# TensorEngine accumulation rolled into a four-trip loop with register-addressed operands, one four-bank PSUM tensor, weighted turn counts and rearranged weight and odd-chunk waits

A Trainium2 kernel in raw Bass, reviewed for correctness before it was run.

## The reference

~~~python
import numpy as np
import jax
import jax.numpy as jnp
def _softmax(x, axis=-1):
    return jax.nn.softmax(x, axis=axis)
def _gelu(x):
    return jax.nn.gelu(x, approximate=True)
def _silu(x):
    return jax.nn.silu(x)
def _sigmoid(x):
    return jax.nn.sigmoid(x)
def _layernorm(x, axis=-1, eps=1e-05):
    m = jnp.mean(x, axis=axis, keepdims=True)
    v = jnp.var(x, axis=axis, keepdims=True)
    return (x - m) / jnp.sqrt(v + eps)
def _scatter_add(tgt, idx, src, axis=0):
    return tgt.at[idx].add(src)
def _segment_sum(src, seg, n):
    return jax.ops.segment_sum(src, seg, n)
kernel_name = 'mk_rec_standalone_d1_rec_r8_546657'
def setup_inputs(seed: int=0):
    np.random.seed(seed)
    _w = jnp.asarray
    def _rec_inputs():
        import jax
        import jax.numpy as jnp
        _rk = jax.random.key(seed)
        r_x = jax.random.randint(jax.random.fold_in(_rk, 1), (512, 6250), 0, 2, jnp.int32)
        return r_x
    r_x = _rec_inputs()
    def _L0_rec_setup():
        import jax, jax.numpy as jnp
        import numpy as np
        B, VOCAB, F = (512, 6250, 64)
        key = jax.random.key(seed)
        k1, k2 = jax.random.split(key, 2)
        x = jax.random.randint(k1, (B, VOCAB), 0, 2, dtype=jnp.int32)
        V = jax.random.normal(k2, (VOCAB, F), dtype=jnp.float32) * 0.05
        bias = jnp.zeros((VOCAB, 1), dtype=jnp.float32)
        g_bias = jnp.zeros((), dtype=jnp.float32)
        return {'x': x, 'V': V, 'bias': bias, 'g_bias': g_bias}
    _L0_rec_all = _L0_rec_setup()
    _L0_rec_in = {k: v for k, v in _L0_rec_all.items() if k in ('V', 'bias', 'g_bias')}
    del _L0_rec_all
    return {'r_x': r_x, 'L0_rec_V': _L0_rec_in['V'], 'L0_rec_bias': _L0_rec_in['bias'], 'L0_rec_g_bias': _L0_rec_in['g_bias']}
def reference(r_x, L0_rec_V, L0_rec_bias, L0_rec_g_bias):
    import jax
    import jax.numpy as jnp
    def _L0_rec_ref(x, V, bias, g_bias):
        import jax, jax.numpy as jnp
        import numpy as np
        B, VOCAB, F = (512, 6250, 64)
        xf = x.astype(V.dtype)
        xv = xf @ V
        sum_sq = jnp.sum(xv * xv, axis=-1)
        sq_sum = xf @ jnp.sum(V * V, axis=-1)
        second_order = 0.5 * (sum_sq - sq_sum)
        linear = g_bias + xf @ bias
        return linear + second_order[:, None]
    y = _L0_rec_ref(r_x, L0_rec_V, L0_rec_bias, L0_rec_g_bias)
    return y
_drawn_inputs = setup_inputs
def setup_inputs(seed=0):
    import zlib
    import numpy as np
    out = dict(_drawn_inputs(seed))
    spreads = {'L0_rec_bias': (0.0, 0.1)}
    factors = {}
    for name, (base, spread) in spreads.items():
        noise = np.random.default_rng([zlib.crc32(name.encode()), seed]).standard_normal(out[name].shape)
        drawn = base * np.exp(spread * noise) if base else spread * noise
        out[name] = jnp.asarray(drawn.astype(out[name].dtype))
    for name, factor in factors.items():
        out[name] = (out[name] * factor).astype(out[name].dtype)
    return out
~~~

## The kernel before

This version passed the check below.

~~~python
import concourse.bass as bass
from concourse import mybir
from contextlib import ExitStack
def factorization_machine(nc, x, V, bias, g_bias, out):
    fp32 = mybir.dt.float32
    bf16 = mybir.dt.bfloat16
    fp8 = mybir.dt.float8e4
    i32 = mybir.dt.int32
    u32 = mybir.dt.uint32
    ALU = mybir.AluOpType
    ACT = mybir.ActivationFunctionType
    AX = mybir.AxisListType
    B, K = x.shape
    F = V.shape[1]
    P = 128
    S = 32
    QUAD = 4
    W = QUAD * S
    NQ = P // S
    T = B // P
    GT = P // S
    G = B // S
    NC = -(-K // P)
    ND = NC // QUAD
    Q = NC * S
    QW = Q // QUAD
    OVER = NQ * Q - K
    START = [i * Q for i in range(NQ - 1)] + [K - Q]
    assert NC == QUAD * ND + 1 and OVER < S and T == QUAD
    E = F + 1
    PARTS = 3
    STRIDE = F + 2
    TOP_BITS = 0xC0C0C0C0
    PAIR = 2
    J = PAIR * QUAD
    W2 = PAIR * W
    NS = ND // PAIR
    HALF = ND // 2
    PIECES = [(t, 0, ND) for t in range(T - 2)] + [(T - 2, 0, HALF), (T - 2, HALF, ND), (T - 1, 0, 6), (T - 1, 6, 10), (T - 1, 10, ND)]
    FIRST_PIECE = list(range(T - 1)) + [T]
    TURNS = []
    for k, (t, d0, d1) in enumerate(PIECES):
        cuts = [0, 1, 3] if (t, d0) == (T - 1, 0) else list(range(d0 // PAIR, d1 // PAIR, 3)) + [d1 // PAIR]
        for s, end in zip(cuts, cuts[1:]):
            TURNS += [(k, t, s, end, [h]) for h in range(PAIR)]
    LAST_TURN = [max(u for u, turn in enumerate(TURNS) if turn[1] == t) for t in range(T)]
    ODD_BEHIND = LAST_TURN[:T - 1] + [LAST_TURN[T - 2] + 4]
    V_LOADS = [(0, 4), (4, 8), (8, 12)]
    CHECKS = [(t, 0, ND, [t]) for t in range(T - 2)] + [(T - 2, 0, HALF, [T - 2]), (T - 2, HALF, ND, [T - 1]), (T - 1, 0, 6, [T]), (T - 1, 10, ND, [T + 2])]
    CHECKED = sum(W * (d1 - d0) + (S if d0 == 0 else 0) for _, d0, d1, _ in CHECKS)
    NP = ND // 2
    NL = len(V_LOADS)
    def chunks(d0, d1):
        return QUAD * d0, QUAD * d1 + (d1 == ND)
    ctx = ExitStack()
    with ctx:
        def sb(name, shape, dt):
            return ctx.enter_context(nc.sbuf_tensor(name, shape, dt))
        def ps(name, shape):
            return ctx.enter_context(nc.psum_tensor(name, shape, fp32))
        def sem(name):
            return ctx.enter_context(nc.semaphore(name))
        x_all = sb("x_all", [P, G * Q], i32)
        x_words = x_all[:, 0:G * QW].bitcast(u32).rearrange("p (t g w) -> p t g w", t=T, g=GT)
        x_turned = x_all[:, G * QW:G * QW + T * ND * P].bitcast(u32).rearrange("p (t d b) -> p t d b", t=T, d=ND)
        x_in = x_all[:, :].rearrange("p (g l) -> p g l", g=G)
        odd_cast = sb("odd_cast", [P, T, GT, S], bf16)
        odd_turned = sb("odd_turned", [P, T, GT, S], bf16)
        v_in = sb("v_in", [P, NC, F], fp32)
        v_rest = sb("v_rest", [P, NC, F], fp32)
        v_sq = sb("v_sq", [P, NC, F], fp32)
        wall = sb("wall", [P, NC, PARTS, STRIDE], bf16)
        bias_in = sb("bias_in", [P, W2], fp32)
        bias_turned = sb("bias_turned", [P, J, S], fp32)
        bias_odd = sb("bias_odd", [P, S], fp32)
        w_sum = sb("w_sum", [P, NC], fp32)
        w_all = sb("w_all", [P, NC], fp32)
        w_rest = sb("w_rest", [P, NC], fp32)
        ones = sb("ones", [P, P], fp32)
        g_in = sb("g_in", [1, PARTS, E], fp32)
        table_in = sb("table_in", [P, 1], fp32)
        xv = sb("xv", [P, T, E], fp32)
        xv_sq = sb("xv_sq", [P, F], fp32)
        y_sb = sb("y_sb", [P, T], fp32)
        seen = sb("seen", [P, GT * S * PAIR], u32)
        seen_any = sb("seen_any", [P, 1], fp32)
        minus_half = sb("minus_half", [P, 1], fp32)
        from_half = sb("from_half", [P, len(CHECKS)], fp32)
        general = sb("general", [1, 1], i32)
        scratch = v_sq[:, :, :].rearrange("p n f -> p (n f)")
        gen_float = scratch[:, 0:B].rearrange("p (g c) -> p g c", g=G)
        gen_turned = scratch[:, B:2 * B]
        gen_weights = scratch[:, 2 * B:2 * B + E]
        gen_sum = scratch[:, 3 * B:3 * B + T * E]
        squares = scratch.bitcast(bf16).rearrange("p (g l) -> p g l", g=GT)
        xv_ps = [ps(f"xv_ps{t}", [P, PARTS, E]) for t in range(T)]
        foreign_ps = ps("foreign_ps", [1, 1])
        gen_ps = ps("gen_ps", [P, T * E])
        g_ps = ps("g_ps", [P, 1])
        x_landed = [sem(f"x_landed{k}") for k in range(len(PIECES))]
        v_landed = [sem(f"v_landed{n}") for n in range(NL)]
        odd_landed = sem("odd_landed")
        bias_landed = sem("bias_landed")
        g_landed = sem("g_landed")
        bias_cleared = sem("bias_cleared")
        overlap_cleared = sem("overlap_cleared")
        bias_cut = sem("bias_cut")
        g_cleared = sem("g_cleared")
        consts_set = sem("consts_set")
        table_loaded = sem("table_loaded")
        bias_turned_ready = sem("bias_turned_ready")
        high_placed = sem("high_placed")
        rest_ready = sem("rest_ready")
        mid_placed = sem("mid_placed")
        low_placed = sem("low_placed")
        v_squared = sem("v_squared")
        v_summed = sem("v_summed")
        w_ready = sem("w_ready")
        w_rest_ready = sem("w_rest_ready")
        w_placed = sem("w_placed")
        odd_cast_ready = sem("odd_cast_ready")
        odd_turned_ready = sem("odd_turned_ready")
        x_turned_ready = sem("x_turned_ready")
        x_seen = sem("x_seen")
        masked = sem("masked")
        multiplied = sem("multiplied")
        xv_ready = sem("xv_ready")
        y_ready = sem("y_ready")
        seen_ready = sem("seen_ready")
        half_squared = sem("half_squared")
        foreign_summed = sem("foreign_summed")
        general_ready = sem("general_ready")
        out_done = sem("out_done")
        gen_x_landed = sem("gen_x_landed")
        gen_float_ready = sem("gen_float_ready")
        gen_turned_ready = sem("gen_turned_ready")
        gen_weights_ready = sem("gen_weights_ready")
        gen_multiplied = sem("gen_multiplied")
        gen_added = sem("gen_added")
        g_spread = sem("g_spread")
        g_added = sem("g_added")
        V_COUNT = 16 * NQ
        def load_v(queue, n, quarters):
            d0, d1 = V_LOADS[n]
            for i in quarters:
                queue.dma_start(
                    v_in[S * i:S * i + S, QUAD * d0:QUAD * d1, :].rearrange("c (s j) f -> c s (j f)", j=J),
                    V[START[i] + S + d0 * W:START[i] + S + d1 * W, :].rearrange("(s c j) f -> c s (j f)", c=S, j=J)
                ).then_inc(v_landed[n], 16)
        def load_odd(queue):
            for i in range(NQ):
                queue.dma_start(v_in[S * i:S * i + S, NC - 1, :], V[START[i]:START[i] + S, :]).then_inc(odd_landed, 16)
        def load_bias(queue):
            queue.dma_start(bias_in[0:1, W2 - S:W2], bias[0:S, :].rearrange("l o -> o l")).then_inc(bias_landed, 16)
            queue.dma_start(bias_in[1:1 + NS, :], bias[S:Q, :].rearrange("(s l) o -> s (l o)", l=W2)
                            ).then_inc(bias_landed, 16)
            for i in range(1, NQ):
                queue.dma_start(bias_in[S * i:S * i + 1 + NS, :],
                                bias[START[i] + S - W2:START[i] + Q, :].rearrange("(s l) o -> s (l o)", l=W2)
                                ).then_inc(bias_landed, 16)
        def load_x(queue, k, quarters=range(NQ)):
            t, d0, d1 = PIECES[k]
            lo, hi = (S + d0 * W if d0 else 0), S + d1 * W
            rows = x.rearrange("(g r m) l -> m r g l", r=S, m=T)[t]
            for i in quarters:
                queue.dma_start(x_words[S * i:S * i + S, t, :, lo // QUAD:hi // QUAD].bitcast(fp8),
                                rows[:, :, START[i] + lo:START[i] + hi]).then_inc(x_landed[k], 16)
        def gen_steps(loop, step):
            with loop(0, NS) as s:
                for j in range(J):
                    step(s * J + j, x_in[:, :, bass.ds(s * W2 + S, W2)].rearrange("p g (c j) -> p j g c", j=J)[:, j],
                         s * J + j)
            step(NC - 1, x_in[:, :, 0:S], NC - 1)
        def halves(words):
            return words.bitcast(bf16).rearrange("p (e h) -> p h e", h=2)[:, 1]
        def v_part(tile, n):
            a, b = chunks(2 * n, 2 * n + 2)
            return tile[:, a:b, :]
        def upper(tile, n):
            a, b = chunks(2 * n, 2 * n + 2)
            return tile[:, a:b, :].bitcast(bf16).rearrange("p n (f h) -> p h n f", h=2)[:, 1]
        def placed(n, part):
            a, b = chunks(2 * n, 2 * n + 2)
            return wall[:, a:b, part, 0:F]
        block = ctx.enter_context(nc.Block())
        @block.sync
        def _(sp):
            for n in range(NL):
                load_v(sp, n, (0, 1))
            load_odd(sp)
            sp.wait_ge(g_cleared, 1)
            sp.dma_start(g_in[:, 0, F:E], g_bias.rearrange("(a b) -> a b", b=1)).then_inc(g_landed, 16)
            y_out = out.rearrange("(p m) o -> p (m o)", m=T)
            sp.wait_ge(y_ready, T)
            sp.dma_start(y_out, y_sb[:, :]).then_inc(out_done, 16)
            sp.wait_ge(general_ready, 1)
            with sp.If(sp.value_load(general[0:1, 0:1], min_val=0, max_val=1) > 0):
                for m in range(T):
                    rows = x.rearrange("(g r m) l -> m r g l", r=S, m=T)[m]
                    for i in range(NQ):
                        sp.dma_start(x_in[S * i:S * i + S, GT * m:GT * m + GT, :],
                                     rows[:, :, START[i]:START[i] + Q]).then_inc(gen_x_landed, 16)
                sp.wait_ge(y_ready, 2 * T)
                sp.dma_start(y_out, y_sb[:, :]).then_inc(out_done, 16)
                sp.wait_ge(out_done, 32)
            sp.wait_ge(out_done, 16)
        @block.gpsimd
        def _(pool):
            def place_low(n):
                pool.wait_ge(rest_ready, n + 1)
                nc.gpsimd.tensor_tensor(placed(n, 2), v_part(v_rest, n), upper(v_rest, n), ALU.subtract
                                        ).then_inc(low_placed, 1)
            def cast_odd(t):
                pool.wait_ge(x_landed[FIRST_PIECE[t]], 16 * NQ)
                nc.gpsimd.tensor_copy(odd_cast[:, t, :, :], x_words[:, t, :, 0:S // QUAD].bitcast(fp8)).then_inc(odd_cast_ready, 1)
            load_x(pool, 0, (0,))
            pool.wait_ge(bias_cleared, 1)
            load_bias(pool)
            load_x(pool, 0, (1, 2, 3))
            place_low(0)
            place_low(1)
            load_x(pool, 1)
            place_low(2)
            place_low(3)
            load_x(pool, 2)
            place_low(4)
            place_low(5)
            cast_odd(0)
            load_x(pool, 3)
            cast_odd(1)
            load_x(pool, 4)
            load_x(pool, 5)
            load_x(pool, 6)
            cast_odd(2)
            cast_odd(3)
        @block.scalar
        def _(act):
            for n in range(NL):
                load_v(act, n, (2, 3))
            act.wait_ge(consts_set, 2)
            nc.scalar.activation(table_in[:, :], ones[:, 0:1], ACT.Square).then_inc(table_loaded, 1)
            def square_and_place_high(n):
                act.wait_ge(v_landed[n // 2], V_COUNT)
                if n == NP - 1:
                    act.wait_ge(overlap_cleared, 1)
                nc.scalar.activation(v_part(v_sq, n), v_part(v_in, n), ACT.Square).then_inc(v_squared, 1)
                nc.scalar.copy(placed(n, 0), upper(v_in, n)).then_inc(high_placed, 1)
            def place_mid(n):
                act.wait_ge(rest_ready, n + 1)
                nc.scalar.copy(placed(n, 1), upper(v_rest, n)).then_inc(mid_placed, 1)
            def place_w(n):
                a, b = chunks(*V_LOADS[n])
                act.wait_ge(w_ready, n + 1 + (n == NL - 1))
                nc.scalar.copy(wall[:, a:b, 0, F], halves(w_all[:, a:b])).then_inc(w_placed, 1)
                act.wait_ge(w_rest_ready, n + 1)
                nc.scalar.copy(wall[:, a:b, 1, F], halves(w_rest[:, a:b])).then_inc(w_placed, 1)
            def check(n):
                t, d0, d1, pieces = CHECKS[n]
                lo, hi = (S + d0 * W if d0 else 0), S + d1 * W
                for k in pieces:
                    act.wait_ge(x_landed[k], 16 * NQ)
                if n:
                    act.wait_ge(half_squared, n)
                nc.scalar.activation(squares[:, :, lo:hi], x_words[:, t, :, lo // QUAD:hi // QUAD].bitcast(fp8), ACT.Square,
                                     bias=minus_half[:, 0:1], accum_out=from_half[:, n:n + 1]).then_inc(half_squared, 1)
            for n in range(NL):
                square_and_place_high(2 * n)
                square_and_place_high(2 * n + 1)
                place_mid(2 * n)
                place_mid(2 * n + 1)
                if n == 1:
                    place_w(0)
                if n:
                    place_w(n)
            act.wait_ge(v_summed, NP)
            for n in range(len(CHECKS)):
                check(n)
            act.wait_ge(general_ready, 1)
            with act.If(act.value_load(general[0:1, 0:1], min_val=0, max_val=1) > 0):
                def step(n, entries, chunk):
                    act.wait_ge(gen_turned_ready, n + 1)
                    nc.scalar.copy(gen_float, entries).then_inc(gen_float_ready, 1)
                act.wait_ge(gen_x_landed, 16 * NQ * T)
                gen_steps(act.Fori, step)
        @block.vector
        def _(dve):
            nc.vector.memset(bias_in[:, :], 0.0).then_inc(bias_cleared, 1)
            nc.vector.memset(ones[:, :], 1.0).then_inc(consts_set, 1)
            nc.vector.memset(minus_half[:, :], -0.5).then_inc(consts_set, 1)
            nc.vector.memset(g_in[:, :, :], 0.0).then_inc(g_cleared, 1)
            def keep_rest(n):
                dve.wait_ge(v_landed[n // 2], V_COUNT)
                if n == NP - 1:
                    dve.wait_ge(overlap_cleared, 1)
                nc.vector.tensor_tensor(v_part(v_rest, n), v_part(v_in, n), upper(v_in, n), ALU.subtract
                                        ).then_inc(rest_ready, 1)
            def sum_squares(n):
                a, b = chunks(2 * n, 2 * n + 2)
                dve.wait_ge(v_squared, n + 1)
                nc.vector.tensor_reduce(w_sum[:, a:b], v_sq[:, a:b, :], AX.X, ALU.add).then_inc(v_summed, 1)
            def weigh(n):
                d0, d1 = V_LOADS[n]
                a, b = chunks(d0, d1)
                if n == 0:
                    dve.wait_ge(bias_turned_ready, 2)
                quads = slice(QUAD * d0, QUAD * d1)
                dve.wait_ge(v_summed, 2 * n + 2)
                if n == NL - 1:
                    nc.vector.scalar_tensor_tensor(w_all[:, NC - 1:NC], w_sum[:, NC - 1:NC], -0.5, bias_odd[:, 0:1],
                                                   ALU.mult, ALU.add).then_inc(w_ready, 1)
                nc.vector.scalar_tensor_tensor(w_all[:, quads].rearrange("p (s j) -> p s j", j=J),
                                               w_sum[:, quads].rearrange("p (s j) -> p s j", j=J), -0.5,
                                               bias_turned[:, :, 1 + d0 // PAIR:1 + d1 // PAIR].rearrange("p j s -> p s j"),
                                               ALU.mult, ALU.add).then_inc(w_ready, 1)
                dve.wait_ge(w_ready, n + 1 + (n == NL - 1))
                nc.vector.tensor_tensor(w_rest[:, a:b], w_all[:, a:b], halves(w_all[:, a:b]), ALU.subtract
                                        ).then_inc(w_rest_ready, 1)
                dve.wait_ge(w_rest_ready, n + 1)
                nc.vector.tensor_tensor(wall[:, a:b, 2, F], w_rest[:, a:b], halves(w_rest[:, a:b]), ALU.subtract
                                        ).then_inc(w_placed, 1)
            def part_words(t, s0, s1):
                return x_words[:, t, :, (S + s0 * W2) // QUAD:(S + s1 * W2) // QUAD]
            def turn(u):
                k, t, s0, s1, words = TURNS[u]
                dve.wait_ge(x_landed[k], 16 * NQ)
                turned = x_turned[:, t, PAIR * s0:PAIR * s1, :].rearrange("p (s d) (g r) -> p d s g r", d=PAIR, r=S)
                entries = part_words(t, s0, s1).rearrange("p g (s c d) -> p d s g c", c=S, d=PAIR)
                nc.vector.transpose(turned[:, words[0]], entries[:, words[0]]).then_inc(x_turned_ready, 1)
            def turn_odd(t):
                dve.wait_ge(odd_cast_ready, t + 1)
                nc.vector.transpose(odd_turned[:, t, :, :], odd_cast[:, t, :, :]).then_inc(odd_turned_ready, 1)
            def combine(t):
                dve.wait_ge(multiplied, t + 1)
                nc.vector.tensor_reduce(xv[:, t, :], xv_ps[t][:, :, :].rearrange("p k e -> p e k"), AX.X, ALU.add
                                        ).then_inc(xv_ready, 1)
                dve.wait_ge(xv_ready, t + 1)
                if t:
                    dve.wait_ge(y_ready, t)
                nc.vector.tensor_tensor_reduce(xv_sq[:, :], xv[:, t, 0:F], xv[:, t, 0:F], 0.5, xv[:, t, F:E],
                                               ALU.mult, ALU.add, y_sb[:, t:t + 1]).then_inc(y_ready, 1)
            last_quarter = S * (NQ - 1)
            keep_rest(0)
            keep_rest(1)
            sum_squares(0)
            sum_squares(1)
            keep_rest(2)
            keep_rest(3)
            sum_squares(2)
            sum_squares(3)
            dve.wait_ge(bias_landed, 16 * (NQ + 1))
            nc.vector.memset(bias_in[last_quarter:last_quarter + 1, W2 - S:W2 - S + OVER], 0.0
                             ).then_inc(bias_cut, 1)
            dve.wait_ge(bias_cut, 1)
            nc.vector.transpose(bias_odd[:, :], bias_in[:, W2 - S:W2]).then_inc(bias_turned_ready, 1)
            nc.vector.transpose(bias_turned[:, :, :], bias_in[:, :].rearrange("p (c j) -> p j c", j=J)
                                ).then_inc(bias_turned_ready, 1)
            weigh(0)
            weigh(1)
            dve.wait_ge(odd_landed, 16 * NQ)
            nc.vector.memset(v_in[last_quarter:last_quarter + OVER, NC - 1, :], 0.0).then_inc(overlap_cleared, 1)
            keep_rest(4)
            keep_rest(5)
            sum_squares(4)
            sum_squares(5)
            weigh(2)
            for t in range(T - 1):
                first = 4 * t
                turn(first)
                turn(first + 1)
                turn(first + 2)
                turn(first + 3)
                turn_odd(t)
                if t:
                    combine(t - 1)
            first = 4 * (T - 1)
            for u in range(first, first + 4):
                turn(u)
            turn_odd(T - 1)
            combine(T - 2)
            turn(first + 4)
            turn(first + 5)
            groups = seen[:, :].rearrange("p (g c) -> p g c", g=GT)
            nc.vector.tensor_tensor(groups, part_words(T - 1, 3, 4), part_words(T - 1, 4, 5), ALU.bitwise_or).then_inc(x_seen, 1)
            turn(first + 6)
            turn(first + 7)
            dve.wait_ge(x_seen, 1)
            nc.vector.tensor_scalar(seen[:, :], seen[:, :], TOP_BITS, None, ALU.bitwise_and).then_inc(masked, 1)
            dve.wait_ge(masked, 1)
            nc.vector.tensor_reduce(seen_any[:, :], seen[:, :], AX.X, ALU.max).then_inc(seen_ready, 1)
            combine(T - 1)
            dve.wait_ge(foreign_summed, 1)
            nc.vector.tensor_scalar(general[0:1, 0:1], foreign_ps[0:1, 0:1], 0.25 * P * GT * CHECKED, None, ALU.not_equal
                                    ).then_inc(general_ready, 1)
            dve.wait_ge(general_ready, 1)
            with dve.If(dve.value_load(general[0:1, 0:1], min_val=0, max_val=1) > 0):
                dve.sem_inc(gen_turned_ready, 1)
                nc.vector.memset(gen_sum, 0.0).then_inc(gen_added, 1)
                dve.wait_ge(gen_added, 1)
                def step(n, entries, chunk):
                    dve.wait_ge(gen_float_ready, n + 1)
                    nc.vector.transpose(gen_turned.rearrange("p (g r) -> p g r", g=G),
                                        gen_float).then_inc(gen_turned_ready, 1)
                    nc.vector.tensor_copy(gen_weights[:, 0:F], v_in[:, bass.ds(chunk, 1), :].rearrange("p n f -> p (n f)")
                                          ).then_inc(gen_weights_ready, 1)
                    nc.vector.tensor_copy(gen_weights[:, F:E], w_all[:, bass.ds(chunk, 1)]).then_inc(gen_weights_ready, 1)
                    dve.wait_ge(gen_multiplied, n + 1)
                    nc.vector.tensor_tensor(gen_sum, gen_sum, gen_ps[:, :], ALU.add).then_inc(gen_added, 1)
                    dve.wait_ge(gen_added, n + 2)
                gen_steps(dve.Fori, step)
                dve.wait_ge(g_spread, 1)
                dve.wait_ge(out_done, 16)
                sums = gen_sum.rearrange("p (t e) -> p t e", t=T)
                nc.vector.tensor_scalar(sums[:, :, F], sums[:, :, F], g_ps[:, 0:1], None, ALU.add).then_inc(g_added, 1)
                dve.wait_ge(g_added, 1)
                for t in range(T):
                    dve.wait_ge(y_ready, T + t)
                    nc.vector.tensor_tensor_reduce(xv_sq[:, :], sums[:, t, 0:F], sums[:, t, 0:F], 0.5, sums[:, t, F:E],
                                                   ALU.mult, ALU.add, y_sb[:, t:t + 1]).then_inc(y_ready, 1)
        @block.tensor
        def _(pe):
            pe.wait_ge(consts_set, 2)
            pe.wait_ge(g_landed, 16)
            nc.tensor.matmul(g_ps[:, 0:1], ones[0:1, :], g_in[0:1, 0, F:E], start=True, stop=True).then_inc(g_spread, 1)
            for t in range(T):
                nc.tensor.matmul(xv_ps[t][:, :, :], ones[0:1, :], g_in[0:1, :, :], start=True, stop=False)
            for u, (k, t, s0, s1, words) in enumerate(TURNS):
                if t == 0:
                    pe.wait_ge(high_placed, s1)
                    pe.wait_ge(mid_placed, s1)
                    pe.wait_ge(low_placed, s1)
                    pe.wait_ge(w_placed, PARTS * -(-s1 // 2))
                pe.wait_ge(x_turned_ready, u + 1)
                for d in [PAIR * s + word for s in range(s0, s1) for word in words]:
                    rows = x_turned[:, t, d, :].bitcast(fp8).rearrange("p (b q) -> p q b", q=QUAD)
                    for q in range(QUAD):
                        last = nc.tensor.matmul(xv_ps[t][:, :, :], rows[:, q, :], wall[:, QUAD * d + q, :, 0:E],
                                                start=False, stop=(u == LAST_TURN[T - 1] and d == ND - 1 and q == QUAD - 1))
                if u == ODD_BEHIND[t]:
                    pe.wait_ge(odd_turned_ready, t + 1)
                    last = nc.tensor.matmul(xv_ps[t][:, :, :], odd_turned[:, t, :, :].rearrange("p g r -> p (g r)"),
                                     wall[:, NC - 1, :, 0:E], start=False, stop=(t < T - 1))
                if u == LAST_TURN[t]:
                    last.then_inc(multiplied, 1)
            pe.wait_ge(seen_ready, 1)
            nc.tensor.matmul(foreign_ps[0:1, 0:1], seen_any[:, :], ones[:, 0:1], start=True, stop=False)
            for n in range(len(CHECKS)):
                pe.wait_ge(half_squared, n + 1)
                last = nc.tensor.matmul(foreign_ps[0:1, 0:1], from_half[:, n:n + 1], ones[:, 0:1], start=False,
                                        stop=(n == len(CHECKS) - 1))
            last.then_inc(foreign_summed, 1)
            pe.wait_ge(general_ready, 1)
            with pe.If(pe.value_load(general[0:1, 0:1], min_val=0, max_val=1) > 0):
                def step(n, entries, chunk):
                    pe.wait_ge(gen_turned_ready, n + 2)
                    pe.wait_ge(gen_weights_ready, n * 2 + 2)
                    pe.wait_ge(gen_added, n + 1)
                    for t in range(T):
                        last = nc.tensor.matmul(gen_ps[:, t * E:t * E + E], gen_turned[:, t * P:t * P + P], gen_weights,
                                                start=True, stop=True)
                    last.then_inc(gen_multiplied, 1)
                with pe.Fori(0, NC) as n:
                    step(n, None, None)
_INS = ['r_x', 'L0_rec_V', 'L0_rec_bias', 'L0_rec_g_bias']
_OUTS = [((512, 1), 'float32')]
def kernel(**inputs):
    import numpy as _np
    import concourse.bacc as _bacc
    from concourse import mybir as _mybir
    from concourse.bass_utils import run_bass_kernel_spmd as _run
    nc = _bacc.Bacc("TRN2", target_bir_lowering=False, num_devices=1)
    arrays, args = {}, []
    for name in _INS:
        a = _np.ascontiguousarray(inputs[name])
        arrays[f"in_{name}_dram"] = a
        args.append(nc.dram_tensor(f"in_{name}_dram", a.shape, _mybir.dt.from_np(a.dtype), kind="ExternalInput").ap())
    for i, (shape, dtype) in enumerate(_OUTS):
        dt = _mybir.dt.from_np(_np.dtype(dtype))
        args.append(nc.dram_tensor(f"out_{i}_dram", shape, dt, kind="ExternalOutput").ap())
    factorization_machine(nc, *args)
    r = _run(nc, [arrays], core_ids=[0])
    got = tuple(r.results[0][f"out_{i}_dram"] for i in range(len(_OUTS)))
    return got[0]
~~~

## The change

The change replaces the unrolled matmul stream over the four row groups with one `pe.Fori(0, T)` body, so the TensorEngine program is about a quarter as long. Every group follows the eight-step schedule of the last group. The coarser transposes of the earlier groups raise `x_turned_ready` by 1 or 3, so each group contributes eight counts. The four accumulators become banks of one PSUM tensor indexed by the loop register. The odd chunk is multiplied midway through every group, and the `g_ps` matmul moves into the general branch.

~~~diff
--- before.py
+++ after.py
@@ -30,8 +30,9 @@
     E = F + 1
     PARTS = 3
     STRIDE = F + 2
     TOP_BITS = 0xC0C0C0C0
+    BANK = 512
     PAIR = 2
     J = PAIR * QUAD
     W2 = PAIR * W
     NS = ND // PAIR
@@ -42,15 +43,18 @@
     for k, (t, d0, d1) in enumerate(PIECES):
         cuts = [0, 1, 3] if (t, d0) == (T - 1, 0) else list(range(d0 // PAIR, d1 // PAIR, 3)) + [d1 // PAIR]
         for s, end in zip(cuts, cuts[1:]):
             TURNS += [(k, t, s, end, [h]) for h in range(PAIR)]
-    LAST_TURN = [max(u for u, turn in enumerate(TURNS) if turn[1] == t) for t in range(T)]
-    ODD_BEHIND = LAST_TURN[:T - 1] + [LAST_TURN[T - 2] + 4]
+    STEPS = [(s, end, h) for _, t, s, end, (h,) in TURNS if t == T - 1]
+    FREED = [1 if t == T - 1 else 1 + 2 * h for _, t, _, _, (h,) in TURNS]
+    assert sum(FREED) == T * len(STEPS)
+    ODD_BEHIND = 4
     V_LOADS = [(0, 4), (4, 8), (8, 12)]
     CHECKS = [(t, 0, ND, [t]) for t in range(T - 2)] + [(T - 2, 0, HALF, [T - 2]), (T - 2, HALF, ND, [T - 1]), (T - 1, 0, 6, [T]), (T - 1, 10, ND, [T + 2])]
     CHECKED = sum(W * (d1 - d0) + (S if d0 == 0 else 0) for _, d0, d1, _ in CHECKS)
     NP = ND // 2
     NL = len(V_LOADS)
+    WEIGHT_WAITS = {0: (NP // 2, 2 * PARTS), ODD_BEHIND: (NP, 3 * PARTS)}
     def chunks(d0, d1):
         return QUAD * d0, QUAD * d1 + (d1 == ND)
     ctx = ExitStack()
     with ctx:
@@ -92,9 +96,10 @@
         gen_turned = scratch[:, B:2 * B]
         gen_weights = scratch[:, 2 * B:2 * B + E]
         gen_sum = scratch[:, 3 * B:3 * B + T * E]
         squares = scratch.bitcast(bf16).rearrange("p (g l) -> p g l", g=GT)
-        xv_ps = [ps(f"xv_ps{t}", [P, PARTS, E]) for t in range(T)]
+        xv_bank = ps("xv_bank", [P, T, BANK])
+        xv_ps = [xv_bank[:, t, 0:PARTS * E].rearrange("p (k e) -> p k e", e=E) for t in range(T)]
         foreign_ps = ps("foreign_ps", [1, 1])
         gen_ps = ps("gen_ps", [P, T * E])
         g_ps = ps("g_ps", [P, 1])
         x_landed = [sem(f"x_landed{k}") for k in range(len(PIECES))]
@@ -324,9 +329,9 @@
                 k, t, s0, s1, words = TURNS[u]
                 dve.wait_ge(x_landed[k], 16 * NQ)
                 turned = x_turned[:, t, PAIR * s0:PAIR * s1, :].rearrange("p (s d) (g r) -> p d s g r", d=PAIR, r=S)
                 entries = part_words(t, s0, s1).rearrange("p g (s c d) -> p d s g c", c=S, d=PAIR)
-                nc.vector.transpose(turned[:, words[0]], entries[:, words[0]]).then_inc(x_turned_ready, 1)
+                nc.vector.transpose(turned[:, words[0]], entries[:, words[0]]).then_inc(x_turned_ready, FREED[u])
             def turn_odd(t):
                 dve.wait_ge(odd_cast_ready, t + 1)
                 nc.vector.transpose(odd_turned[:, t, :, :], odd_cast[:, t, :, :]).then_inc(odd_turned_ready, 1)
             def combine(t):
@@ -366,11 +371,11 @@
             for t in range(T - 1):
                 first = 4 * t
                 turn(first)
                 turn(first + 1)
+                turn_odd(t)
                 turn(first + 2)
                 turn(first + 3)
-                turn_odd(t)
                 if t:
                     combine(t - 1)
             first = 4 * (T - 1)
             for u in range(first, first + 4):
@@ -419,29 +424,30 @@
         @block.tensor
         def _(pe):
             pe.wait_ge(consts_set, 2)
             pe.wait_ge(g_landed, 16)
-            nc.tensor.matmul(g_ps[:, 0:1], ones[0:1, :], g_in[0:1, 0, F:E], start=True, stop=True).then_inc(g_spread, 1)
-            for t in range(T):
-                nc.tensor.matmul(xv_ps[t][:, :, :], ones[0:1, :], g_in[0:1, :, :], start=True, stop=False)
-            for u, (k, t, s0, s1, words) in enumerate(TURNS):
-                if t == 0:
-                    pe.wait_ge(high_placed, s1)
-                    pe.wait_ge(mid_placed, s1)
-                    pe.wait_ge(low_placed, s1)
-                    pe.wait_ge(w_placed, PARTS * -(-s1 // 2))
-                pe.wait_ge(x_turned_ready, u + 1)
-                for d in [PAIR * s + word for s in range(s0, s1) for word in words]:
-                    rows = x_turned[:, t, d, :].bitcast(fp8).rearrange("p (b q) -> p q b", q=QUAD)
-                    for q in range(QUAD):
-                        last = nc.tensor.matmul(xv_ps[t][:, :, :], rows[:, q, :], wall[:, QUAD * d + q, :, 0:E],
-                                                start=False, stop=(u == LAST_TURN[T - 1] and d == ND - 1 and q == QUAD - 1))
-                if u == ODD_BEHIND[t]:
-                    pe.wait_ge(odd_turned_ready, t + 1)
-                    last = nc.tensor.matmul(xv_ps[t][:, :, :], odd_turned[:, t, :, :].rearrange("p g r -> p (g r)"),
-                                     wall[:, NC - 1, :, 0:E], start=False, stop=(t < T - 1))
-                if u == LAST_TURN[t]:
-                    last.then_inc(multiplied, 1)
+            with pe.Fori(0, T) as t:
+                turned = x_turned[:, bass.ds(t, 1), :, :].rearrange("p t d b -> p (t d) b")
+                odd = odd_turned[:, bass.ds(t, 1), :, :].rearrange("p t g r -> p (t g r)")
+                sums = xv_bank[:, bass.ds(t, 1), 0:PARTS * E].rearrange("p t e -> p (t e)")
+                nc.tensor.matmul(sums, ones[0:1, :], g_in[0:1, :, :].rearrange("p k e -> p (k e)"), start=True, stop=False)
+                for n, (s0, s1, word) in enumerate(STEPS):
+                    if n in WEIGHT_WAITS:
+                        placed_parts, placed_w = WEIGHT_WAITS[n]
+                        pe.wait_ge(high_placed, placed_parts)
+                        pe.wait_ge(mid_placed, placed_parts)
+                        pe.wait_ge(low_placed, placed_parts)
+                        pe.wait_ge(w_placed, placed_w)
+                    pe.wait_ge(x_turned_ready, t * len(STEPS) + (n + 1))
+                    for d in [PAIR * s + word for s in range(s0, s1)]:
+                        rows = turned[:, d, :].bitcast(fp8).rearrange("p (b q) -> p q b", q=QUAD)
+                        for q in range(QUAD):
+                            last = nc.tensor.matmul(sums, rows[:, q, :], wall[:, QUAD * d + q, :, 0:E], start=False,
+                                                    stop=(d == ND - 1 and q == QUAD - 1))
+                    if n == ODD_BEHIND - 1:
+                        pe.wait_ge(odd_turned_ready, t + 1)
+                        nc.tensor.matmul(sums, odd, wall[:, NC - 1, :, 0:E], start=False, stop=False)
+                last.then_inc(multiplied, 1)
             pe.wait_ge(seen_ready, 1)
             nc.tensor.matmul(foreign_ps[0:1, 0:1], seen_any[:, :], ones[:, 0:1], start=True, stop=False)
             for n in range(len(CHECKS)):
                 pe.wait_ge(half_squared, n + 1)
@@ -449,8 +455,9 @@
                                         stop=(n == len(CHECKS) - 1))
             last.then_inc(foreign_summed, 1)
             pe.wait_ge(general_ready, 1)
             with pe.If(pe.value_load(general[0:1, 0:1], min_val=0, max_val=1) > 0):
+                nc.tensor.matmul(g_ps[:, 0:1], ones[0:1, :], g_in[0:1, 0, F:E], start=True, stop=True).then_inc(g_spread, 1)
                 def step(n, entries, chunk):
                     pe.wait_ge(gen_turned_ready, n + 2)
                     pe.wait_ge(gen_weights_ready, n * 2 + 2)
                     pe.wait_ge(gen_added, n + 1)
~~~

## The check

The check is the build for the chip, then a run in the instruction-level simulator with its race detector on. The run must end, and the outputs must be finite and agree with the reference within bounds. The ways it can end:

A. it passes
B. a data race: two accesses to the same memory (SBUF, PSUM or DRAM) that nothing orders, a PSUM bank conflict among them
C. a semaphore race: a wait that different increments can meet, or an increment or clear that is not ordered with a wait and can change what the wait sees
D. deadlock or hang: instructions wait on each other for ever, whether the build finds the cycle, the simulator stops, or the run times out
E. NaN or inf turns up in an output or on the way
F. wrong values: finite, but they differ from the reference by more than the check allows
G. a read of memory that was never written or still holds another tile's data, or an access out of bounds
H. the build refuses the kernel: no space, an operand or instruction that the hardware rules do not allow, or a check of the builder such as low-precision accumulation
I. the chip stops the program with an error

## The review, before the run

**Constants.** NC=49, ND=12, NP=6, NL=3. STEPS is (0,1,0), (0,1,1), (1,3,0), (1,3,1), (3,5,0), (3,5,1), (5,6,0), (5,6,1). There are 20 turns.

**Turn counts: safe.** For t<3, FREED is 1, 3, 1, 3, so the semaphore reaches 8t+1, 8t+4, 8t+5, 8t+8. Step n waits for `t * len(STEPS) + (n + 1)`.
- Steps 1 to 3 need the first odd-word turn, which brings the count to 4.
- Step 4 needs 5, and steps 5 to 7 need 8.
- For t=3 each turn adds 1, in STEPS order.
- Only DVE increments this semaphore, and the total of 32 matches the assert.

**Step coverage: safe.** The d order is 0, 1, 2, 4, 3, 5, 6, 8, 7, 9, 10, 11. The final matmul has d=11, q=3, so `stop` and `multiplied` fall on the right instruction.

**PSUM: safe.** Each `t` owns 512 fp32, exactly one 2 KiB bank. The `start=True` matmul of trip t clears only its own bank. `combine(t)` waits `multiplied >= t+1` while PE writes another bank. Seven banks suffice.

**Deadlock: none found.** `turn_odd(t)` moved earlier, but its cast depends only on that group's first piece. `combine(t-1)` still follows every turn that trip t-1 needs.

**g_ps: safe.** DVE uses it only inside the general branch, behind `g_spread`.

**Weights in `wall`: least trust.** `WEIGHT_WAITS = {0: (NP // 2, 2 * PARTS), ODD_BEHIND: (NP, 3 * PARTS)}` has keys 0 and 4. At n=0 PE waits for high, mid and low >= 3 and `w_placed >= 6`. That covers chunks 0 to 23, exactly what steps 0 to 3 multiply. The full counts (6 and 9) are awaited only at the top of step 4.

The odd matmul sits under `if n == ODD_BEHIND - 1`, at the end of step 3. It reads `wall[:, NC - 1, :, 0:E]`, which is chunk 48. `chunks(10, 12)` gives 40:49, so chunk 48 belongs to placement n=5 and to `place_w(2)`/`weigh(2)`. In trip 0 this read comes before the waits that cover those writers.

The odd matmul's only new wait is `odd_turned_ready >= t + 1`. What it carries:
- **Low part:** pool runs `place_low(5)` before `cast_odd(0)`, which feeds `turn_odd(0)`. Ordered.
- **w, part 2:** DVE runs `weigh(2)` before the turns. Ordered.
- **High part (ACT):** DVE's last wait on ACT is `v_squared >= 6`. That increment is on the Square of n=5, issued before `nc.scalar.copy(placed(n, 0), ...)` for n=5. Not ordered.
- **Mid part (ACT):** `place_mid(5)` comes later still. Not ordered.
- **w, parts 0 and 1 (ACT):** `place_w(2)` itself waits for DVE's `weigh(2)`, and DVE never waits for it afterwards. Not ordered.

No path through `x_landed` helps, because pool waits on nothing from ACT. ACT's writes to `wall[:, 48, 0:2, :]` are therefore unordered with PE's read in trip 0. The old code placed the odd matmul of t=0 after turn 3, whose waits already demanded 6 and 9. From trip 1 on, the step-4 waits of trip 0 cover it.

**Timing.** DVE still has a reduction, four small operations and two wide turns after the last Square, and PE then runs about twenty matmuls. ACT has about five copies left. The x load is also larger than the V load. The bytes have probably landed by then, so values would look right. A happens-before race detector should still report the pair. If they had not landed, the read would return unwritten memory.

**Build questions.**
- `sums` is [P,195] while the moving operand is [P,3,65]. The element counts agree.
- `"p t e -> p (t e)"` merges a size-one dimension whose step is 512.
- fp8 stationary operands are now register-addressed.
- `then_inc(x_turned_ready, FREED[u])` uses 3 on a compute engine, while the Trainium skill's overview speaks of compute increments by 1.

Nothing shown refuses any of these, but none is exercised by the earlier version.

**Numerics.** Same products and fp32 accumulation, with only the order changed.

Chances: A 6%, B 77%, C 2%, D 1%, E 2%, F 1%, G 3%, H 7%, I 1%.
Forecast: B.

## The result

The version failed with a data race.

~~~text
RaceCondition: Single-core race (core 0)
READ(wall) without proper synchronization with prior op WRITE(wall) which is Activation instruction #27, but this READ is only synchronized with Activation instructions through #26.
Prior Instruction I-200 : ACT TensorCopy out=[dt.bfloat16@wall_set+7920:[[9702, 128], [198, 9], [1, 64]]] in=[dt.bfloat16@v_in_set+5121:[[6272, 128], [2, 576]]]  update:S[high_placed]++1
Current Instruction I-805 :  PE Matmult out=[dt.float32@xv_bank_set:R[PE_tmp_677][[2048, 128], [1, 195]]] in=[dt.bfloat16@wall_set+9504:[[9702, 128], [66, 3], [1, 65]], dt.bfloat16@odd_turned_set:R[PE_tmp_803][[512, 128], [1, 128]]] start_tensor_calc=False stop_tensor_calc=False tile_size=(128, 128) tile_position=(0, 0) 
~~~

## The repair

A later version passed the same check. Against the failing version:

~~~diff
--- before.py
+++ after.py
@@ -31,7 +31,6 @@
     PARTS = 3
     STRIDE = F + 2
     TOP_BITS = 0xC0C0C0C0
-    BANK = 512
     PAIR = 2
     J = PAIR * QUAD
     W2 = PAIR * W
@@ -44,16 +43,13 @@
         cuts = [0, 1, 3] if (t, d0) == (T - 1, 0) else list(range(d0 // PAIR, d1 // PAIR, 3)) + [d1 // PAIR]
         for s, end in zip(cuts, cuts[1:]):
             TURNS += [(k, t, s, end, [h]) for h in range(PAIR)]
-    STEPS = [(s, end, h) for _, t, s, end, (h,) in TURNS if t == T - 1]
-    FREED = [1 if t == T - 1 else 1 + 2 * h for _, t, _, _, (h,) in TURNS]
-    assert sum(FREED) == T * len(STEPS)
-    ODD_BEHIND = 4
+    LAST_TURN = [max(u for u, turn in enumerate(TURNS) if turn[1] == t) for t in range(T)]
+    ODD_BEHIND = LAST_TURN[:T - 1] + [LAST_TURN[T - 2] + 4]
     V_LOADS = [(0, 4), (4, 8), (8, 12)]
     CHECKS = [(t, 0, ND, [t]) for t in range(T - 2)] + [(T - 2, 0, HALF, [T - 2]), (T - 2, HALF, ND, [T - 1]), (T - 1, 0, 6, [T]), (T - 1, 10, ND, [T + 2])]
     CHECKED = sum(W * (d1 - d0) + (S if d0 == 0 else 0) for _, d0, d1, _ in CHECKS)
     NP = ND // 2
     NL = len(V_LOADS)
-    WEIGHT_WAITS = {0: (NP // 2, 2 * PARTS), ODD_BEHIND: (NP, 3 * PARTS)}
     def chunks(d0, d1):
         return QUAD * d0, QUAD * d1 + (d1 == ND)
     ctx = ExitStack()
@@ -97,8 +93,7 @@
         gen_weights = scratch[:, 2 * B:2 * B + E]
         gen_sum = scratch[:, 3 * B:3 * B + T * E]
         squares = scratch.bitcast(bf16).rearrange("p (g l) -> p g l", g=GT)
-        xv_bank = ps("xv_bank", [P, T, BANK])
-        xv_ps = [xv_bank[:, t, 0:PARTS * E].rearrange("p (k e) -> p k e", e=E) for t in range(T)]
+        xv_ps = [ps(f"xv_ps{t}", [P, PARTS, E]) for t in range(T)]
         foreign_ps = ps("foreign_ps", [1, 1])
         gen_ps = ps("gen_ps", [P, T * E])
         g_ps = ps("g_ps", [P, 1])
@@ -192,6 +187,8 @@
         def _(sp):
             for n in range(NL):
                 load_v(sp, n, (0, 1))
+            sp.wait_ge(bias_cleared, 1)
+            load_bias(sp)
             load_odd(sp)
             sp.wait_ge(g_cleared, 1)
             sp.dma_start(g_in[:, 0, F:E], g_bias.rearrange("(a b) -> a b", b=1)).then_inc(g_landed, 16)
@@ -218,10 +215,7 @@
             def cast_odd(t):
                 pool.wait_ge(x_landed[FIRST_PIECE[t]], 16 * NQ)
                 nc.gpsimd.tensor_copy(odd_cast[:, t, :, :], x_words[:, t, :, 0:S // QUAD].bitcast(fp8)).then_inc(odd_cast_ready, 1)
-            load_x(pool, 0, (0,))
-            pool.wait_ge(bias_cleared, 1)
-            load_bias(pool)
-            load_x(pool, 0, (1, 2, 3))
+            load_x(pool, 0)
             place_low(0)
             place_low(1)
             load_x(pool, 1)
@@ -330,7 +324,7 @@
                 dve.wait_ge(x_landed[k], 16 * NQ)
                 turned = x_turned[:, t, PAIR * s0:PAIR * s1, :].rearrange("p (s d) (g r) -> p d s g r", d=PAIR, r=S)
                 entries = part_words(t, s0, s1).rearrange("p g (s c d) -> p d s g c", c=S, d=PAIR)
-                nc.vector.transpose(turned[:, words[0]], entries[:, words[0]]).then_inc(x_turned_ready, FREED[u])
+                nc.vector.transpose(turned[:, words[0]], entries[:, words[0]]).then_inc(x_turned_ready, 1)
             def turn_odd(t):
                 dve.wait_ge(odd_cast_ready, t + 1)
                 nc.vector.transpose(odd_turned[:, t, :, :], odd_cast[:, t, :, :]).then_inc(odd_turned_ready, 1)
@@ -372,9 +366,9 @@
                 first = 4 * t
                 turn(first)
                 turn(first + 1)
-                turn_odd(t)
                 turn(first + 2)
                 turn(first + 3)
+                turn_odd(t)
                 if t:
                     combine(t - 1)
             first = 4 * (T - 1)
@@ -425,28 +419,27 @@
         def _(pe):
             pe.wait_ge(consts_set, 2)
             pe.wait_ge(g_landed, 16)
-            with pe.Fori(0, T) as t:
-                turned = x_turned[:, bass.ds(t, 1), :, :].rearrange("p t d b -> p (t d) b")
-                odd = odd_turned[:, bass.ds(t, 1), :, :].rearrange("p t g r -> p (t g r)")
-                sums = xv_bank[:, bass.ds(t, 1), 0:PARTS * E].rearrange("p t e -> p (t e)")
-                nc.tensor.matmul(sums, ones[0:1, :], g_in[0:1, :, :].rearrange("p k e -> p (k e)"), start=True, stop=False)
-                for n, (s0, s1, word) in enumerate(STEPS):
-                    if n in WEIGHT_WAITS:
-                        placed_parts, placed_w = WEIGHT_WAITS[n]
-                        pe.wait_ge(high_placed, placed_parts)
-                        pe.wait_ge(mid_placed, placed_parts)
-                        pe.wait_ge(low_placed, placed_parts)
-                        pe.wait_ge(w_placed, placed_w)
-                    pe.wait_ge(x_turned_ready, t * len(STEPS) + (n + 1))
-                    for d in [PAIR * s + word for s in range(s0, s1)]:
-                        rows = turned[:, d, :].bitcast(fp8).rearrange("p (b q) -> p q b", q=QUAD)
-                        for q in range(QUAD):
-                            last = nc.tensor.matmul(sums, rows[:, q, :], wall[:, QUAD * d + q, :, 0:E], start=False,
-                                                    stop=(d == ND - 1 and q == QUAD - 1))
-                    if n == ODD_BEHIND - 1:
-                        pe.wait_ge(odd_turned_ready, t + 1)
-                        nc.tensor.matmul(sums, odd, wall[:, NC - 1, :, 0:E], start=False, stop=False)
-                last.then_inc(multiplied, 1)
+            nc.tensor.matmul(g_ps[:, 0:1], ones[0:1, :], g_in[0:1, 0, F:E], start=True, stop=True).then_inc(g_spread, 1)
+            for t in range(T):
+                nc.tensor.matmul(xv_ps[t][:, :, :], ones[0:1, :], g_in[0:1, :, :], start=True, stop=False)
+            for u, (k, t, s0, s1, words) in enumerate(TURNS):
+                if t == 0:
+                    pe.wait_ge(high_placed, s1)
+                    pe.wait_ge(mid_placed, s1)
+                    pe.wait_ge(low_placed, s1)
+                    pe.wait_ge(w_placed, PARTS * -(-s1 // 2))
+                pe.wait_ge(x_turned_ready, u + 1)
+                for d in [PAIR * s + word for s in range(s0, s1) for word in words]:
+                    rows = x_turned[:, t, d, :].bitcast(fp8).rearrange("p (b q) -> p q b", q=QUAD)
+                    for q in range(QUAD):
+                        last = nc.tensor.matmul(xv_ps[t][:, :, :], rows[:, q, :], wall[:, QUAD * d + q, :, 0:E],
+                                                start=False, stop=(u == LAST_TURN[T - 1] and d == ND - 1 and q == QUAD - 1))
+                if u == ODD_BEHIND[t]:
+                    pe.wait_ge(odd_turned_ready, t + 1)
+                    last = nc.tensor.matmul(xv_ps[t][:, :, :], odd_turned[:, t, :, :].rearrange("p g r -> p (g r)"),
+                                     wall[:, NC - 1, :, 0:E], start=False, stop=(t < T - 1))
+                if u == LAST_TURN[t]:
+                    last.then_inc(multiplied, 1)
             pe.wait_ge(seen_ready, 1)
             nc.tensor.matmul(foreign_ps[0:1, 0:1], seen_any[:, :], ones[:, 0:1], start=True, stop=False)
             for n in range(len(CHECKS)):
@@ -456,7 +449,6 @@
             last.then_inc(foreign_summed, 1)
             pe.wait_ge(general_ready, 1)
             with pe.If(pe.value_load(general[0:1, 0:1], min_val=0, max_val=1) > 0):
-                nc.tensor.matmul(g_ps[:, 0:1], ones[0:1, :], g_in[0:1, 0, F:E], start=True, stop=True).then_inc(g_spread, 1)
                 def step(n, entries, chunk):
                     pe.wait_ge(gen_turned_ready, n + 2)
                     pe.wait_ge(gen_weights_ready, n * 2 + 2)
~~~

## Which parts matter

Each of these was run through the same check:

- only the part of the repair at lines 221 to 224 (from `load_x(pool, 0, (0,))`) of the failing version: deadlocked ("DeadlockException: Deadlock detected! / simulate(): machine quiescent with 17 timeline(s) still parked — deadlock: /   core 0 I-1013: parked on SemWait { wait: SyncWait { sync_type: semaphore, id: 128, ant_name: Some("w_placed"), wait_mode: sem_ge_imm, wait_value: Some(6), wait_reg: None }, receive_overhead_ns: 12 }")
- only the part of the repair at lines 333 to 378 (from `nc.vector.transpose(turned[:, words[0]], entries[:, words[0]]).then_in`) of the failing version: failed with a data race, as before
- the repair without its part at lines 34 to 34 (from `BANK = 512`) of the failing version: passed the check
- the repair without its part at lines 221 to 224 (from `load_x(pool, 0, (0,))`) of the failing version: failed with a data race ("RaceCondition: Single-core race (core 0) / WRITE(bias_in) without proper synchronization with prior op WRITE(bias_in) that updates bias_landed to 16, but this WRITE only waited on bias_landed >= 0. Both are SDMA packets (numbered per (queue, engine) ring, over the whole run, in the order their producers registered them): prior is packets on SWDGE queue 0 (qPoolDynamic) engines 0,1,2,3,4,5,6,7,8,9,10,11,12,13,14,15 (#1 on engine 0); current is packets on HWDGE queue of SP (qSPDynamicHW) engines 0 (#6 on engine 0): different DMA queues, and nothing but a w")

## Why

**The fault.** Three lines cause it:
- `WEIGHT_WAITS = {0: (NP // 2, 2 * PARTS), ODD_BEHIND: (NP, 3 * PARTS)}`
- `ODD_BEHIND = 4`
- `if n == ODD_BEHIND - 1:`

The full weight waits stand at the top of step 4. The odd matmul stands at the end of step 3, just before them, and it reads chunk `NC - 1` = 48.

**The message.** One row of `wall` per chunk is 3 × 66 = 198 elements.
- The read starts at 9504 = 48 × 198 and its stationary operand is `odd_turned`, so I-805 is the odd matmul.
- The write starts at 7920 = 40 × 198 and covers 9 chunks, 40 to 48. It raises `high_placed`, so it is `nc.scalar.copy(placed(n, 0), upper(v_in, n))` for n = 5.

**Why PE is not behind that copy.** In trip 0, PE has waited only for `high_placed` >= 3. The other path is `pe.wait_ge(odd_turned_ready, t + 1)`. It leads to DVE, and DVE's last wait on ACT before `turn_odd(0)` is `v_squared` >= 6 in `sum_squares(5)`. The n = 5 Square raises that count, and ACT issues it just before the copy.

The tool's "through #26" against "#27" is this one-instruction gap. Counting ACT's six DMA starts and no waits, the Square is 26th and the copy 27th. That numbering is inferred.

The trip must be trip 0: its step 4 waits for `high_placed` >= 6, which orders every later trip.

**What the repair removes.** The unrolled PE stream returns. For t = 0, turns 2 and 3 have s1 = 6, so PE waits for 6, 6, 6 and 9. Only after turn 3 (`LAST_TURN[0]`) does it issue the odd matmul. This is a real semaphore order, so it cures the race. It does so by giving up the loop.

**What has nothing to do with it.**
- The DVE part (`FREED[u]` back to 1, `turn_odd` moved later), alone, still raced. A later odd transpose adds no wait on ACT's copy. With 20 increments against waits up to 32, that mixture would also have hung (by reading; the run reported only the race).
- Deleting `BANK = 512` is only tidying, since the repaired code no longer uses it: the repair without its part at line 34 passed.
- The bias move is unrelated. Undoing it in the repaired version gives the kernel before, which passed with `load_bias(pool)`.

The two runs on the bias lines show only a half-made move. With the pool part alone, nobody calls `load_bias`. In code order DVE stops at `dve.wait_ge(bias_landed, 16 * (NQ + 1))`, ahead of `weigh(0)`. PE then stays at the first step's wait for `w_placed` >= 6, which needs that `weigh(0)`. With the pool part left out of the repair, both queues load `bias_in`, and the tool reports two unordered DMA writes.

**Smallest repair, not run.** Key the second entry of `WEIGHT_WAITS` by `ODD_BEHIND - 1`, so that the full counts are awaited before step 3. No producer of those counts waits on PE before raising them, so no cycle appears.

**Not settled.** By reading, ACT's `place_mid(5)` and `place_w(2)` are unordered with the same matmul, but the message names only the high copy. The build accepted the register-addressed operands. No run shows the loop form finishing with right values.

## On a chip

It could do harm: if ACT were late, PE would multiply the first row group's odd chunk by whatever `wall` held, giving wrong sums without an error. This rests on the code and on the Trainium skill's architecture overview, which calls engines independent processors and unsynchronised access to shared memory a real hazard. No chip run is shown, and the copy may usually land in time.

## The review in hindsight

The forecast B was right and named the reported pair. The deciding step was to ask which chunk each matmul reads, not which step it sits in: "It reads `wall[:, NC - 1, :, 0:E]`, which is chunk 48." `chunks(10, 12)` then assigned chunk 48 to placement n = 5, outside the counts awaited at n = 0.

The review next followed the remaining wait, `odd_turned_ready`, back through DVE to ACT. It found that the path stops at the n = 5 Square, "issued before `nc.scalar.copy(placed(n, 0), ...)` for n=5". That is the gap between #26 and #27 in the message.

It also separated likely timing from order: "The bytes have probably landed by then", yet the detector should report the pair. This kept B apart from F and G.

Its listing of the mid and w parts as unordered follows from the code, but the message does not confirm it. Its build doubts about the register-addressed operands did not come true: the simulator ran as far as I-805. No real flaw shows.

## What to carry to other kernels

When waits are regrouped or a matmul is moved within its schedule, list for each matmul the slices it reads, find the producer that writes each slice, and compare that producer's count with the waits already passed. Out-of-sequence pieces such as a leftover chunk need this most, because they may belong to the last producer while running in the middle of the schedule. A wait that reaches an engine indirectly orders that engine's work at most up to the instruction whose increment was awaited; the next instruction on that engine is still free unless another wait covers it.
